# A change to a kernel

A Trainium2 kernel in raw Bass. Each change is traced through the code before it is run; then its result is given, and at the end why.

## The inputs

From the reference program:

~~~python
kernel_name = 'mk_seq_postln_d2_jaxref_r8_2af678'
~~~

The reference program's inputs, by name, type and shape:

~~~text
L0_attn_u: float32 [8, 256, 256]
L0_attn_Wq: float32 [256, 256]
L0_attn_bq: float32 [256]
L0_attn_Wk: float32 [256, 256]
L0_attn_bk: float32 [256]
L0_attn_Wv: float32 [256, 256]
L0_attn_bv: float32 [256]
L0_attn_convq_w: float32 [256, 1, 3]
L0_attn_convq_b: float32 [256]
L0_attn_convk_w: float32 [256, 1, 3]
L0_attn_convk_b: float32 [256]
L0_attn_ssm_kernel: float32 [256, 256]
L0_attn_D_skip: float32 [256]
L0_attn_Wo: float32 [256, 256]
L0_attn_bo: float32 [256]
L0_ffn_ln1_w: float32 [256]
L0_ffn_ln2_w: float32 [256]
L0_ffn_Wq: float32 [256, 256]
L0_ffn_Wk: float32 [256, 256]
L0_ffn_Wv: float32 [256, 256]
L0_ffn_Wo: float32 [256, 256]
L0_ffn_A: float32 [256, 16]
L0_ffn_B: float32 [16, 1024]
L0_ffn_W_in_base: float32 [1024, 256]
L0_ffn_W_up_base: float32 [1024, 256]
L0_ffn_W_down: float32 [256, 1024]
L1_attn_Wq: float32 [256, 256]
L1_attn_Wk: float32 [256, 256]
L1_attn_Wv: float32 [256, 256]
L1_attn_Wo: float32 [256, 256]
L1_ffn_gate_w: float32 [64, 256]
L1_ffn_experts_w1: float32 [64, 176, 256]
L1_ffn_experts_w2: float32 [64, 256, 176]
L1_ffn_shared_gate_up: float32 [704, 256]
L1_ffn_shared_down: float32 [256, 352]
~~~

## The kernel

This version passes the check below. Parts that the changes do not touch are left out, as marked.

~~~python
from contextlib import ExitStack
import numpy as np
import concourse.bass as bass
from concourse import mybir
P = 128
NB, L, D = 8, 256, 256
KT = D // P
TT = L // P
NT = NB * TT
HEADS, HD = 16, 16
PAIR = 2 * HD
GROUPS = P // PAIR
F_MLP = 1024
FT = F_MLP // P
R_MOD = 16
# ... lines 16 to 24 left out
QUADS = CHUNKS // 4
# ... lines 26 to 32 left out
NFFT = 2 * L
FREQ_TILES = L // P
# ... lines 35 to 47 left out
CST = {"ident": 0, "iota": 128, "region": 192, "parts": 256, "chunk": 259, "token": 261, "heads": 261 + TT, "gather": 261 + TT + P,
# ... lines 49 to 52 left out
def constants():
    p = np.arange(P)
    c = np.zeros((P, CST_N), np.float32)
    c[:, 0:128] = np.eye(P)
    c[:, 128:192] = np.arange(E_N)
    c[:, 192:256] = np.arange(E_N) * CAP + P
    for n, groups in enumerate(((0, 4, 6), (1, 5, 7), (2,))):
        c[:, 256 + n] = np.isin(p // R_MOD, groups)
    for k in range(2):
        at = 2 * p + k
        chunk = np.where(at < CHUNKS, at % STREAMS * STREAM + at // STREAMS, CHUNKS)
# ... lines 64 to 66 left out
        c[:, CST["former"] + 2 + k] = np.where(begins, 0, E_N)
    c[:, 261:261 + TT] = (np.arange(TT) * P + p[:, None]) * TOPK
    c[:, CST["heads"]:CST["heads"] + P] = p[:, None] // HD == p[None, :] // HD
    c[:, CST["gather"]:CST["gather"] + P] = (p[:, None] % PAIR < HD) & (p[:, None] % HD == p[None, :] % R_MOD)
    blank = np.full((E_N + SPARE + 1, P, XW - D), -1, np.float32)
    blank[:, :, 0] = PAIRS + np.arange((E_N + SPARE + 1) * P).reshape(-1, P)
    b = np.zeros((P, CSB_N), np.float32)
    b[:, 0:128] = np.eye(P)
    b[:, 128:256] = 1
    b[:, 256:384] = p[:, None] < p[None, :]
# ... lines 77 to 100 stand in the diff
    q_parts = nc.dram_tensor("q_parts", (3, P, KT * L), BF16, kind="Internal").ap()
    k_parts = nc.dram_tensor("k_parts", (5, P, KT * L), BF16, kind="Internal").ap()
    y_rows = nc.dram_tensor("y_rows", (Y_ROWS, D), F32, kind="Internal").ap()
    with ExitStack() as ctx:
        def sb(name, shape, dt=F32):
            return ctx.enter_context(nc.sbuf_tensor(name, shape, dt))
        def sem(name):
            return ctx.enter_context(nc.semaphore(name))
        bank = ctx.enter_context(nc.psum_tensor("bank", [P, 8, 512], F32))
        cst, csb = sb("cst", [P, CST_N]), sb("csb", [P, CSB_N], BF16)
        ident, iota, region = cst[:, 0:128], cst[:, 128:192], cst[:, 192:256]
        part_of, chunk_no, token_row = cst[:, 256:259], cst[:, 259:261], cst[:, 261:261 + TT]
        same_head, gather = cst[:, CST["heads"]:CST["heads"] + P], cst[:, CST["gather"]:CST["gather"] + P]
        former_no, kept = cst[:, CST["former"]:CST["former"] + 2], cst[:, CST["former"] + 2:CST["former"] + 4]
# ... lines 115 to 121 stand in the diff
        b_w = {n: sb(f"b_w{n}", [P, KT, D]) for n in "qkv"}
        b_wo = sb("b_wo", [P, KT, D])
        b_a = sb("b_a", [P, KT, P])
        w_in, w_up = sb("w_in", [P, KT, F_MLP]), sb("w_up", [P, KT, F_MLP])
        w_down = sb("w_down", [P, FT, D])
# ... lines 127 to 130 left out
        X = sb("X", [P, NT, D])
        TOPW = sb("TOPW", [P, NT, TOPK])
        uT = sb("uT", [P, KT, L])
# ... lines 134 to 139 stand in the diff
        Yre, Yim = pr[0], pr[2]
        z = sb("z", [P, KT, L])
        xn = v_sb
# ... lines 143 to 146 left out
        for s, r in (("A", bank[:, 5, :].rearrange("p (a b) -> p a b", a=TT)), ("B", att), ("D", bank[:, 6, :].rearrange("p (a b) -> p a b", a=TT)),
                     ("R", None), ("F", qc)):
            nrm[s] = dict(r=r, st=sb(f"st{s}", [P, TT, 6]), mv=sb(f"mv{s}", [P, TT, 2]), v=sb(f"v{s}", [P, TT]),
                          y=sb(f"y{s}", [P, TT]), var=f"n_var{s}", inv=f"n_inv{s}")
# ... lines 151 to 153 left out
        xnT = kc
        part = {n: products[:, 2 * i:2 * i + 2].rearrange("p n f d -> p (n f d)").bitcast(BF16)[:, 0:3 * KT * L]
                .rearrange("p (n k l) -> p n k l", n=3, k=KT) for i, n in enumerate("qk")}
        rest = {"q": z, "k": kvT}
        stack = {n: sb(f"stack_{n}", [P, HEADS // KT, KT, L], BF16) for n in "qk"}
# ... lines 159 to 169 left out
        b_b, b_rest = (actT[:, n * FT // 2:(n + 1) * FT // 2, :].rearrange("p a b -> p (a b)") for n in range(2))
# ... lines 171 to 173 left out
        woa = vh[:, :, 0:P]
# ... lines 175 to 187 left out
        zeros = sgt
        spare = sb("spare", [P, 2])
        ce, cb, co, crow = (sb(n, [P, 2]) for n in ("ce", "cb", "co", "crow"))
# ... lines 191 to 197 stand in the diff
        def again(rows, a, b):
            for t in dead:
                if t[1] + a * b <= t[0].shape[1]:
# ... lines 201 to 210 left out
        yg = [t[:].rearrange("p a b -> p (a b)")[:, 0:TOPK * D].rearrange("p (k d) -> p k d", k=TOPK) for t in (w_in, w_up, actT)]
        yg.append(products[:].rearrange("p n f d -> p (n f) d")[:, 0:TOPK, :])
        ON_PE = TOPK - 1
        diag = [stack[n][:].rearrange("p h k l -> p (h k l)").bitcast(F32)[:, t * ON_PE * P:(t + 1) * ON_PE * P]
                .rearrange("p (k c) -> p k c", k=ON_PE) for n in "qk" for t in range(2)]
        ids, choice, found = sb("ids", [P, STREAMS], I32), sb("choice", [P, STREAMS]), sb("found", [P, 4, TOPK])
# ... lines 217 to 224 stand in the diff
            "d_rank d_pos d_dest d_copied d_scat d_sg d_sgt d_sact d_sd d_base "
            "ch_a ch_b ch_d ch_r ch_f r_tab r_row r_table r_fill "
            "m_w0 m_x0 m_w1 m_x1 m_w2 m_x2 m_w3 m_x3 m_ids ch_m r_spot r_all m_xT m_xT_out m_h m_hs m_y m_y_out m_st0 m_st1 m_st2 m_st3 "
            "f_ld0 f_ld1 f_ld2 f_ld3 f_st0 f_st1   f_diag f_sum f_r f_out n_varF n_invF").split()}
        def need(eng, name, value):
            if isinstance(value, int) and value <= 0:
                return
            eng.wait_ge(S[name], value)
        def first(b):
            return isinstance(b, int) and b == 0
        def alone(eng):
            if eng.engine == nc.vector.engine:
                eng.memset(spare[:, 0:1], 0.0)
            else:
                eng.tensor_tensor(spare[:, 1:2], ones_row[:, 0:1], ones_row[:, 1:2], ALU.mult).then_inc(S["p_spare"], 1)
# ... lines 240 to 251 left out
                self.wait()
        ORDER = {
            "fill": {
# ... lines 255 to 281 stand in the diff
                "act": """u0 u1 D1 u2 D2k u3 u4 u5 u6 u7 u8 u9 D4 u10 S0 u11 S1 u12 D4m S2 u13 u14 B6a B6b f0 f1 f2 f3 f4 f5 f6 f7""",
                "dve": """u0 u1 u2 u3 u4 D2v u5 D2w u6 u7 D3n u8 u9 D3o u10 S0 u11 S1 u12 D4m S2 D4t SD B6b f0 D4k f1 f2 f3 D5p f4 D4w D5h f5 f6 f7 L8_0 L8_1""",
                "pool": """u1 G0 u2 G1 u3 G2 u4 G3 u5 G4 u6 G5 u7 G6 D3n u8 G7 u9 G8 u10 G9 u11 G10 u12 G11 D6 H0 H1 LB_0 H2 H3 LB_1""",
            },
            "last": {
                "pe": """E1_0 E2k_0 E2x_0 E1_1 E2q_0 E2k_1 E3_0 E2x_1 E2q_1 E4_0 E3_1 E4l_0 E4_1 E4l_1 E5_0 S0 S1 E5_1 S2 DTb SDa SDb""",
                "act": """E1_0 E2k_0 E1_1 E2k_1 E4_0 E4m_0 E4_1 E4m_1 S0 S1 S2""",
                "dve": """E2v_0 E2w_0 E3n_0 E2v_1 E3o_0 E2w_1 E3n_1 E4m_0 E3o_1 E4t_0 E4k_0 E4m_1 E5p_0 E4t_1 E4k_1 E5h_0 E5p_1 DTa DTb E5h_1 DTe S0 S1 S2 D4w SD""",
                "pool": """H4 H5 H6 H7 ED_0 H8 H9 ED_1 H10 H11 D6""",
            },
        }
        LAG = {"Z": -1, "A": 0, "C": 0, "B": 1, "D": 2, "G": 3, "H": 2, "E": 2, "L": 1}
        STAGE = {"u": "B", "f": "B", "S": "D"}
        def turns(eng, who, parts):
            def turn(it, kind="turn"):
                for name in ORDER[kind][who].split():
                    b = it - LAG[STAGE.get(name[0], name[0])]
                    if isinstance(b, int) and not 0 <= b < NB:
                        continue
                    parts[name](b)
            turn(-1, "fill")
            turn(0, "first")
            turn(1, "second")
            turn(2)
            with eng.Fori(3, NB - 1) as it:
                turn(it)
            turn(NB - 1)
            turn(NB, "last_but_one")
            turn(NB + 1, "last")
# ... lines 311 to 358 left out
        def unit_heads(u):
            if u < GROUPS:
                return [(u, eh, par) for eh in range(KT) for par in range(2)]
            return [((u - GROUPS) // KT, (u - GROUPS) % KT, par) for par in range(2)]
        block = ctx.enter_context(nc.Block())
        def psum(n, a=0, b=512):
            return bank[:, n, a:b]
        def psum3(n):
            return bank[:, n, :].rearrange("p (a b) -> p a b", a=2)
# ... lines 368 to 372 left out
        def halves_of(n):
            return bank[:, n, 0:2 * P].rearrange("p (a b) -> p a b", a=2)
        @block.sync
# ... lines 376 to 389 stand in the diff
            for n in "qkvo":
                sp.dma_start(d_w[n][:], d[f"d_w{n}"]).then_inc(S["ld_d"], 16)
            sp.dma_start(X[:, TT:, :], u[:, TT:, :]).then_inc(S["ld_d"], 16)
            sp.dma_start(gate_w[:], d["gate_w"]).then_inc(S["ld_d"], 16)
            sp.dma_start(sh_gu[:], d["sh_gu"]).then_inc(S["ld_d"], 16)
            sp.dma_start(sh_dn[:, 0:2, :], d["sh_dn"][0:256].rearrange("(k p) n -> p k n", p=P)).then_inc(S["ld_d"], 16)
            sp.dma_start(sh_dn[0:SH_I - 256, 2, :], d["sh_dn"][256:SH_I]).then_inc(S["ld_d"], 16)
            def next_uT(b):
                sp.wait_ge(S["a_q"], b)
                n = slice(b, b + 1) if isinstance(b, int) else bass.ds(b, 1)
                sp.dma_start(uT[:], d["uT"][n].rearrange("o p k l -> p (o k) l")).then_inc(S["ld_uT"], 16)
# ... lines 401 to 441 left out
            sp.wait_ge(S["set_pool"], 1)
# ... lines 443 to 481 left out
        def _(pool):
            for t in (q_sb, k_sb):
# ... lines 484 to 488 left out
            pool.memset(zeros[:], 0.0).then_inc(S["set_pool"], 1)
            pool.wait_ge(S["ld_vec"], 16)
            pool.wait_ge(S["ld_ssm"], 48)
            pool.tensor_tensor(ssm[0:1, 0, :], ssm[0:1, 0, :], mixed[0:1, :], ALU.add).then_inc(S["set_skip"], 1)
            def A3(b):
                if first(b):
                    pool.wait_ge(S["a_X"], 2)
                    pool.wait_ge(S["ld_u"], 32)
                else:
                    pool.wait_ge(S["a_pr"], b + 1)
                    pool.tensor_tensor(Yre, pr[0], pr[1], ALU.subtract).then_inc(S["a_Y"], 1)
                    pool.tensor_tensor(Yim, pr[2], pr[3], ALU.add).then_inc(S["a_Y"], 1)
                if isinstance(b, int) and b == 1:
# ... lines 502 to 507 stand in the diff
                def part(b):
                    pool.wait_ge(S["b_rec"], b * UNITS + u + 1)
                    p = prob[:, u % PROBS, :].rearrange("p (h k) -> p h k", k=w)
                    r = rec[:, u, 0:n].rearrange("p (h o) -> p h o", o=1).broadcast_to([P, n, w])
                    pool.tensor_tensor(p, p, r, ALU.mult).then_inc(S["b_scaled"], 1)
                return part
            def inverse_root(which):
                m = nrm[which]
                def part(b):
                    pool.wait_ge(S[m["var"]], b + 1)
                    pool.tensor_tensor(m["y"][:], m["v"][:], minus_half[:], ALU.pow).then_inc(S[m["inv"]], 1)
                return part
            def root_half(which, tt):
                m, at = nrm[which], slice(tt, tt + 1)
                def part(b):
                    pool.wait_ge(S[m["var"]], b + 1 + tt)
                    pool.tensor_tensor(m["y"][:, at], m["v"][:, at], minus_half[:, at], ALU.pow).then_inc(S[m["inv"]], 1)
                return part
            def C2v(b):
                for i, n in enumerate("qk"):
                    pool.wait_ge(S["b_second"], b * 2 + i + 1)
                    pool.tensor_tensor(part[n][:, 2], rest[n][:], part[n][:, 1], ALU.subtract).then_inc(S["b_third"], 1)
            def C2h(b):
# ... lines 531 to 538 left out
            def D6(b):
                if first(b):
# ... lines 541 to 544 left out
                if isinstance(b, int) and b == NB - 1:
                    pool.wait_ge(S["p_spare"], NB)
# ... lines 547 to 551 left out
                else:
                    ones = ones_row[:, 0:1].rearrange("p (t o) -> p t o", o=1).broadcast_to([P, TT, XW])
                    pool.tensor_tensor(x3_copy[:], x3_row[:], ones, ALU.mult).then_inc(S["d_copied"], 1)
            def scatter(n):
                def part(b):
                    if n == 0:
                        need(pool, "p_spare", b + 1)
                        pool.wait_ge(S["d_copied"], b + 1)
# ... lines 560 to 566 stand in the diff
                need(pool, "p_spare", c.no + NB + 1)
                pool.wait_ge(S["m_ids"], c.no + 1)
                late = isinstance(c.no, int) and c.no >= QUADS - 2
                pool.wait_ge(S["m_y_out"], 2 * c.no + (1 if late else 2))
                alone(pool)
                for k in range(4):
                    if late and k == 2:
# ... lines 574 to 585 left out
        def _(pe):
            def project(out, w, x):
                for eh in range(KT):
                    for kt in range(KT):
# ... lines 590 to 600 stand in the diff
            def turn_tiles(out, x):
                for a in range(2):
                    for b in range(2):
                        t = turn(out[:, b * 256 + a * P:b * 256 + (a + 1) * P], x[:, a, b * P:(b + 1) * P])
                return t
# ... lines 606 to 610 left out
            def A1k(b):
                if first(b):
                    pe.wait_ge(S["set_pool"], 1)
                    idle(5, 7)
                pe.wait_ge(S["ld_uT"], b * 16 + 16)
                if first(b):
                    pe.wait_ge(S["ld_ak"], 16)
                need(pe, "b_rest", b * 2)
                project(psum(5), a_w["k"], uT).then_inc(S["a_k"], 1)
            def A1v(b):
                if first(b):
                    pe.wait_ge(S["ld_av"], 16)
                need(pe, "b_v_out", b)
                project(psum(4), a_w["v"], uT).then_inc(S["a_v"], 1)
            def A1q(b):
                if first(b):
                    pe.wait_ge(S["ld_aq"], 16)
                else:
                    pe.wait_ge(S["a_k_out"], b + 1)
                project(psum(3 if first(b) else 5), a_w["q"], uT).then_inc(S["a_q"], 1)
            def A2(b):
# ... lines 632 to 667 stand in the diff
                            for kt in range(KT):
                                mm = pe.matmul(psum(1, eh * P, (eh + 1) * P), b_wo[:, kt, eh * P:(eh + 1) * P],
                                               b_a[:, kt, :], start=(kt == 0), stop=(kt == KT - 1))
                        mm.then_inc(S["set_fold"], 1)
                return A4
# ... lines 673 to 680 stand in the diff
                        for et in range(KT):
                            mm = pe.matmul(psum(1, dh * D + et * P, dh * D + (et + 1) * P), b_w["v"][:, et, dh * P:(dh + 1) * P],
                                           woa[:, et, :], start=True, stop=True)
                    mm.then_inc(S["set_fold"], 1)
            def C1(b):
                if first(b):
                    idle(11, 7)
                pe.wait_ge(S["b_xn"], b + 1)
                pe.wait_ge(S["a_r"], b + 1)
                turn_tiles(psum(5), xn).then_inc(S["b_hT"], 1)
            def C2(b):
                if first(b):
                    idle(2, 7)
                pe.wait_ge(S["b_h1"], b + 1)
                pe.wait_ge(S["a_z"], b * 2 + 2)
                project(psum(4), b_w["q"], h1T).then_inc(S["b_q"], 1)
                pe.wait_ge(S["b_xT"], b + 1)
                project(psum(5), b_w["k"], h1T).then_inc(S["b_k"], 1)
            def C2v(b):
                pe.wait_ge(S["b_rest"], b * 2 + 1)
                if first(b):
                    pe.wait_ge(S["set_fold"], 4)
                by_token(psum(4), h1T, b_wvo).then_inc(S["b_v"], 1)
# ... lines 704 to 762 left out
            def B6b(b):
                pe.wait_ge(S["b_mixed"], b + 1)
                pe.matmul(psum(1, 0, L), gather, mixed[:], start=True, stop=True).then_inc(S["b_mod"], 1)
            def mlp(f):
                def part(b):
                    if f == 0 and first(b):
                        pe.wait_ge(S["ld_mlp"], 48)
                        pe.wait_ge(S["set_dve"], 8)
# ... lines 771 to 782 left out
            def B8(b):
# ... lines 784 to 871 left out
            def D1(b):
                pe.wait_ge(S["b_x2"], b + 1)
                need(pe, "d_pos", b)
                turn_tiles(psum(6), x2).then_inc(S["d_xT"], 1)
            def D2(b):
                if first(b):
                    pe.wait_ge(S["ld_d"], 144)
# ... lines 879 to 886 left out
            def D3(b):
                pe.wait_ge(S["d_vh"], b + 1)
                by_token(psum(6), vh, d_w["o"]).then_inc(S["d_o"], 1)
            def D4(b):
                pe.wait_ge(S["d_x3"], b + 1)
                turn_tiles(psum(7), x3).then_inc(S["d_x3T"], 1)
# ... lines 893 to 933 left out
            def DTb(b):
# ... lines 935 to 1004 left out
        def _(act):
            act.dma_start(a_w["v"][:], d["a_wv"]).then_inc(S["ld_av"], 16)
            act.dma_start(vec[:], d["vec"]).then_inc(S["ld_vec"], 16)
            act.dma_start(cst[:], d["cst"]).then_inc(S["ld_cst"], 16)
            act.dma_start(csb[:], d["csb"]).then_inc(S["ld_cst"], 16)
            def column(name, kt):
                return vec[:, VEC[name] + kt:VEC[name] + kt + 1]
            act.wait_ge(S["ld_vec"], 16)
            act.wait_ge(S["set_pool"], 1)
            act.activation(th[:, 0:1], ones_row[:, 0:1], ACT.Identity)
            def biased(n, dst, at, bank_no, used):
                def part(b):
                    bk = 3 if n == "q" and first(b) else bank_no
                    act.wait_ge(S[f"a_{n}"], b + 1)
                    need(act, used, b)
                    for eh in range(KT):
                        i = act.activation(dst[:, eh, at:at + L], psum(bk, eh * L, (eh + 1) * L), ACT.Identity,
                                           bias=column("b" + n, eh))
                    i.then_inc(S[f"a_{n}_out"], 1)
                return part
            def A2(b):
                act.wait_ge(S["a_kvT"], b + 1)
                need(act, "b_third", b * 2)
                need(act, "a_X", b * 2)
                act.activation(kvT[:], psum3(5), ACT.Copy).then_inc(S["a_kvT_out"], 1)
            def C1(b):
# ... lines 1031 to 1037 left out
            def C2(b):
# ... lines 1039 to 1042 left out
            def C2v(b):
# ... lines 1044 to 1073 left out
            def B6b(b):
# ... lines 1075 to 1095 left out
            def E1(tt):
                def part(b):
                    act.wait_ge(S["d_xT"], b + 1 + tt)
                    need(act, "d_q", b)
                    act.activation(half(x2T, tt), halves_of(EVEN[tt]), ACT.Copy).then_inc(S["d_xT_out"], 1)
                return part
            def E2k(tt):
                def part(b):
                    act.wait_ge(S["d_k_ps"], b + 1 + tt)
                    need(act, "d_kv", b)
                    act.activation(half(d_k, tt), halves_of(ODD[tt]), ACT.Copy, scale=float(D) ** 0.5 / L).then_inc(S["d_k_out"], 1)
                return part
            def E4(tt):
                def part(b):
                    act.wait_ge(S["d_x3T"], b + 1 + tt)
                    need(act, "d_sg", b * 3)
                    act.activation(half(x3T, tt), halves_of(ODD[tt]), ACT.Copy).then_inc(S["d_x3T_out"], 1)
# ... lines 1113 to 1118 left out
            def D4m(b):
# ... lines 1120 to 1123 left out
            def shared(n):
                w = SH_TILES[n][1]
                def part(b):
                    act.wait_ge(S["d_sg"], b * 3 + n + 1)
                    if n == 0 and first(b):
                        act.wait_ge(S["r_fill"], 64)
                    need(act, "d_sact", b * 3 + n)
# ... lines 1131 to 1137 stand in the diff
            def silu(c):
                for j in range(2):
                    act.wait_ge(S["m_h"], 2 * c.no + j + 1)
# ... lines 1141 to 1144 left out
            def collect(c):
                s = c.slot(YG)
                if first(c.no):
# ... lines 1148 to 1174 left out
        def _(dve):
# ... lines 1176 to 1197 left out
            dve.wait_ge(S["ld_vec"], 16)
            dve.wait_ge(S["ld_cst"], 32)
            dve.wait_ge(S["set_pool"], 1)
            def conv(n, src, dst):
                def part(b):
                    if n == "k":
                        ca.start(b)
                        need(dve, "b_h2", b)
                    else:
                        need(dve, "a_x1", b)
                    dve.wait_ge(S[f"a_{n}_out"], b + 1)
                    for eh in range(KT):
                        i = dve.tensor_scalar(dst[:, eh, :], src[:, eh, 2:2 + L], col(f"c{n}w", eh, 3, 2), col(f"c{n}b", eh),
                                              ALU.mult, ALU.add)
                    ca.link(i)
                    for j in (1, 0):
                        for eh in range(KT):
                            i = dve.scalar_tensor_tensor(dst[:, eh, :], src[:, eh, j:j + L], col(f"c{n}w", eh, 3, j),
                                                         dst[:, eh, :], ALU.mult, ALU.add)
                        if j == 1:
                            ca.link(i)
                    i.then_inc(S[f"a_{n}c"], 1)
                    if n == "k":
                        dve.wait_ge(S["a_kc"], b + 1)
                        dve.wait_ge(S["a_v_out"], b + 1)
                        need(dve, "a_kvT", b)
                        dve.tensor_tensor(kv[:], kc[:], v_sb[:], ALU.mult).then_inc(S["a_kv"], 1)
                return part
            def A3(b):
                if first(b):
                    dve.wait_ge(S["set_pe"], 3)
                    for n, t in enumerate((tabA, tabB, tabD)):
                        i = dve.tensor_copy(t[:], psum3(n))
                    i.then_inc(S["set_dve"], 1)
                    dve.wait_ge(S["set_dve"], 1)
                dve.wait_ge(S["a_X"], b * 2 + 2)
                for n, left in (("q", 16), ("k", 32)):
                    need(dve, f"st_{n}w", b * left)
                need(dve, "a_y", b * 2)
                for n, (bk, tab) in enumerate(((4, tabA), (5, tabB), (4, tabB), (5, tabD))):
                    i = dve.tensor_tensor(pr[n], psum3(bk), tab[:], ALU.mult)
                i.then_inc(S["a_pr"], 1)
                if first(b):
                    dve.wait_ge(S["a_pr"], 1)
                    dve.tensor_tensor(Yre, pr[0], pr[1], ALU.subtract).then_inc(S["a_Y"], 1)
                    dve.tensor_tensor(Yim, pr[2], pr[3], ALU.add).then_inc(S["a_Y"], 1)
            cs = Chain(dve, "set_dve", 0)
            def split_b(b):
                if first(b):
                    dve.wait_ge(S["ld_b"], 128)
                    cs.k = 1
                    cs.link(dve.tensor_copy(b_part[0], b_b))
                    cs.link(dve.tensor_tensor(b_rest, b_b, b_part[0], ALU.subtract))
            def split_rest(b):
                if first(b):
                    cs.link(dve.tensor_copy(b_part[1], b_rest))
                    cs.link(dve.tensor_tensor(b_part[2], b_rest, b_part[1], ALU.subtract))
            def stack_b(b):
                if first(b):
# ... lines 1257 to 1276 stand in the diff
                m = nrm["A"]
                ca.start(b, 4)
                dve.tensor_tensor(m["r"], psum3(5), slots(X, b), ALU.add).then_inc(S["a_r"], 1)
                dve.wait_ge(S["a_r"], b + 1)
                moments(ca, m).then_inc(S["n_varA"], 1)
            def A5o(b):
                dve.wait_ge(S["n_invA"], b + 1)
                scaled(nrm["A"], {tt: slot(b, tt) for tt in range(TT)}).then_inc(S["a_x1"], 1)
            def A6(b):
                dve.wait_ge(S["a_x1"], b + 1)
# ... lines 1287 to 1292 left out
                dve.scalar_tensor_tensor(nrm["R"]["v"][:], ms[:], RMS_EPS, psum3(5)[:, :, 0], ALU.add, ALU.max).then_inc(S["n_varR"], 1)
            def A6o(b):
                dve.wait_ge(S["n_invR"], b + 1)
                for tt in range(TT):
                    i = dve.tensor_scalar(xn[:, tt, :], slot(b, tt), nrm["R"]["y"][:, tt:tt + 1], None, ALU.mult)
                i.then_inc(S["b_xn"], 1)
            def C1(b):
                if first(b):
                    dve.wait_ge(S["set_fold"], 3)
                    dve.tensor_copy(b_wvo[:], psum3(1)).then_inc(S["set_fold"], 1)
            def C2(b):
# ... lines 1304 to 1324 left out
            def B6(b):
# ... lines 1326 to 1332 left out
                dve.tensor_tensor(m_stack[last], mh[last], m_stack[last], ALU.subtract).then_inc(S["b_mh"], 1)
# ... lines 1334 to 1343 left out
            def B8(b):
# ... lines 1345 to 1350 left out
                moments(cbn, m).then_inc(S["n_varB"], 1)
                dve.wait_ge(S["n_invB"], b + 1)
# ... lines 1353 to 1362 left out
            def L8(tt):
                r = d_kv[:, tt, :]
                def part(b):
                    dve.wait_ge(S["b_dn"], b + 1 + tt)
                    dve.scalar_tensor_tensor(r, slot(b, tt), 2.0, psum(DOWN[tt], 0, D), ALU.mult, ALU.add).then_inc(S["b_r"], 1)
                    dve.wait_ge(S["b_r"], b + 1 + tt)
                    moments_half(cbn, nrm["B"], tt, r).then_inc(S["n_varB"], 1)
                    dve.wait_ge(S["n_invB"], b + 1 + tt)
# ... lines 1371 to 1374 left out
            def E2v(tt):
                def part(b):
# ... lines 1377 to 1381 left out
                    dve.tensor_tensor(halves_of(EVEN[tt]), half(d_k, tt), halves_of(EVEN[tt]), ALU.mult).then_inc(S["d_kv"], 1)
# ... lines 1383 to 1387 left out
            def E2w(tt):
                def part(b):
                    dve.wait_ge(S["d_q"], b + 1 + tt)
                    need(dve, "d_o", b)
                    if tt == 0:
                        dve.tensor_tensor(half(vh, 0), halves_of(ODD[0]), half(d_cs, 0), ALU.mult).then_inc(S["d_vh"], 1)
# ... lines 1394 to 1399 left out
            def E3n(tt):
                r = psum(EVEN[tt], 0, D)
                def part(b):
                    dve.wait_ge(S["d_o"], b + 1 + tt)
                    dve.wait_ge(S["b_x2"], b + 1 + tt)
                    dve.tensor_tensor(r, r, x2[:, tt, :], ALU.add).then_inc(S["d_r"], 1)
                    dve.wait_ge(S["d_r"], b + 1 + tt)
                    moments_half(cd, nrm["D"], tt, r).then_inc(S["n_varD"], 1)
                return part
            def E3o(tt):
                def part(b):
                    dve.wait_ge(S["n_invD"], b + 1 + tt)
# ... lines 1412 to 1441 left out
            def E5p(tt):
                def part(b):
                    dve.wait_ge(S["d_rank"], b + 1 + tt)
                    dve.tensor_tensor(pos[:, tt, :], psum(EVEN[tt], 2 * E_N, 3 * E_N), region, ALU.add).then_inc(S["d_pos"], 1)
# ... lines 1446 to 1469 left out
            def D2w(b):
# ... lines 1471 to 1473 left out
            def D3(b):
# ... lines 1475 to 1477 left out
                dve.tensor_tensor(m["r"], psum3(6), x2[:], ALU.add).then_inc(S["d_r"], 1)
                dve.wait_ge(S["d_r"], b + 1)
                moments(cd, m).then_inc(S["n_varD"], 1)
            def D3o(b):
                dve.wait_ge(S["n_invD"], b + 1)
# ... lines 1483 to 1485 left out
            def D4m(b):
                dve.wait_ge(S["d_lg"], b + 1)
                dve.tensor_reduce(nlg[:], psum(6, 0, TT * E_N).rearrange("p (t e) -> p t e", t=TT), AX, ALU.max, negate=True).then_inc(S["d_max"], 1)
            def D4t(b):
# ... lines 1490 to 1499 left out
            def D4k(b):
# ... lines 1501 to 1510 left out
            def D4w(b):
# ... lines 1512 to 1525 left out
            def D5p(b):
# ... lines 1527 to 1532 left out
            def D5h(b):
# ... lines 1534 to 1545 left out
            def SD(b):
# ... lines 1547 to 1551 left out
            def DTa(b):
# ... lines 1553 to 1568 left out
                cr.link(dve.tensor_tensor(cb[:], chunk_no, cb[:], ALU.subtract))
                cr.link(dve.scalar_tensor_tensor(co[:], cb[:], float(P), co[:], ALU.mult, ALU.add))
                cr.link(dve.scalar_tensor_tensor(crow[:], ce[:], float(CAP), co[:], ALU.mult, ALU.add))
                cr.step(dve.tensor_scalar(ctab[:, 1:4:2], crow[:], float(P), None, ALU.add))
# ... lines 1573 to 1580 left out
            def DTb(b):
                dve.wait_ge(S["r_row"], 1)
                for k in range(2):
                    dve.tensor_copy(table[:, k * 2 * P:(k + 1) * 2 * P], bank[0:1, 0, k * 2 * P:(k + 1) * 2 * P]).then_inc(S["r_table"], 1)
            def DTe(b):
                dve.wait_ge(S["r_all"], 1)
                cr.link(dve.tensor_copy(expert_of.rearrange("p (c k) -> p k c", k=2), psum3(6)[:, :, 0:P]))
# ... lines 1588 to 1594 stand in the diff
                        **{f"S{n}": shared(n) for n in range(3)}, "SD": SD})
            for ch, more in ((ca, 0), (cbn, 2), (cd, 11)):
                assert ch.k == ch.per + more, (ch.name, ch.k, ch.per)
            cm = Chain(dve, "ch_m", 1)
# ... lines 1599 to 1619 left out
            def result(c):
                for j in range(2):
# ... lines 1622 to 1624 left out
                    dve.tensor_copy(yc[s], bank[:, to:to + 2, 0:D]).then_inc(S["m_y_out"], 1)
# ... lines 1626 to 1628 left out
            def add_last(c):
# ... lines 1630 to 1636 left out
                dve.tensor_tensor(m["r"][:, h, :], m["r"][:, h, :], psum(s, 0, D), ALU.add).then_inc(S["f_r"], 1)
# ... lines 1638 to 1645 left out
def layouts(x):
# ... lines 1647 to 1667 left out
    a["b_wo"], a["b_a"], a["b_b"] = tiles(x["L0_ffn_Wo"]), tiles(np.tile(x["L0_ffn_A"], (1, P // R_MOD))), np.tile(x["L0_ffn_B"], (P // R_MOD, 1))
# ... lines 1669 to 1692 left out
~~~

## The check

Each version is built for the chip and then run in the instruction-level simulator with its race detector on. The run must end, and the outputs must be finite and agree with the reference within bounds. A version can fail by a data race, a semaphore race, a deadlock, NaN or inf, wrong values, a read of memory that it has not written, or a refusal by the build. The simulator fills memory that was never written with NaN and refuses most reads of bytes that still belong to an earlier tile.

## Change 1, to the kernel above

~~~diff
--- before.py
+++ after.py
@@ -77,24 +77,24 @@
     tri = np.where(p[None, :] <= p[:, None], 0, NEG)
     b[:, 384:512] = tri
     t = np.arange(L)[:, None]
-    f = np.arange(L)[None, :]
-    w = 2 * np.pi * ((t * f) % NFFT) / NFFT
-    re, im = np.cos(w), -np.sin(w)
-    sign = 1.0 - 2.0 * (np.arange(L) % 2)
-    im_packed = im.copy()
-    im_packed[:, 0] = sign
-    re_nyq = re[:, :P].copy()
-    re_nyq[:, 0] = sign
-    fwd = np.concatenate([re, im_packed, im[:, :P], re_nyq], 1)
-    fwd = fwd.reshape(KT, P, 6 * P).transpose(1, 0, 2)
-    weight = np.where(np.arange(L) == 0, 1.0, 2.0)[:, None] / NFFT
-    ire = weight * re.T
-    iim = weight * im.T
-    iim[0] = sign / NFFT
-    inv = np.concatenate([ire, iim], 0).reshape(2 * FREQ_TILES, P, L).transpose(1, 0, 2)
+    even, odd = 2 * p[None, :], 2 * p[None, :] + 1
+    packed = np.where(even == 0, L, even)
+    def angle(f):
+        return 2 * np.pi * ((t * f) % NFFT) / NFFT
+    long = np.concatenate([np.cos(angle(even)), np.cos(angle(odd)), -np.sin(angle(even)), -np.sin(angle(odd)), np.cos(angle(packed))], 1)
+    long[:, 2 * P] = 0
+    long[:, 4 * P + 1:] = long[:, 1:P]
+    long = long.reshape(KT, P, 5 * P).transpose(1, 0, 2)
+    def half_angle(f):
+        return np.pi * (((2 * t[0:P] + 1) * f) % (2 * NFFT)) / NFFT
+    fold = np.stack([np.cos(half_angle(even)), np.cos(half_angle(odd)), -np.sin(half_angle(packed)), -np.sin(half_angle(odd))], 1)
+    weight = np.full((P, 4, 1), 2.0 / NFFT)
+    weight[0, 0], weight[0, 2] = 1.0 / NFFT, 1.0 / NFFT
+    unfold = weight * fold.transpose(2, 1, 0)
     return {
         "blank": blank, "cst": c, "csb": b.astype(mybir.dt.np(BF16)),
-        "fwd": np.ascontiguousarray(fwd, np.float32), "inv": np.ascontiguousarray(inv, np.float32),
+        "long": np.ascontiguousarray(long, np.float32), "fold": np.ascontiguousarray(fold, np.float32),
+        "unfold": np.ascontiguousarray(unfold, np.float32),
     }
 def build(nc, d):
     x_rows = nc.dram_tensor("x_rows", (X_ROWS, XW), F32, kind="Internal").ap()
@@ -115,7 +115,8 @@
         identb, onesb, beforeb = csb[:, 0:128], csb[:, 128:256], csb[:, 256:384]
         masks = [csb[:, 384:512].rearrange("p (o k) -> p o k", o=1).broadcast_to([P, n, P]) for n in (4, 2)]
         vec = sb("vec", [P, VEC_N])
-        fwd, inv = sb("fwd", [P, KT, 6 * P]), sb("inv", [P, 2 * FREQ_TILES, L])
+        long = sb("long", [P, KT, 5 * P])
+        fold, unfold = sb("fold", [P, 4, P]), sb("unfold", [P, 4, P])
         ssm = sb("ssm", [P, KT, D])
         a_w = {n: sb(f"a_w{n}", [P, KT, D]) for n in "qkvo"}
         bo = sb("bo", [P, D])
@@ -134,6 +135,7 @@
         q_sb, k_sb = sb("q_sb", [P, KT, L + 2]), sb("k_sb", [P, KT, L + 2])
         v_sb, qc, kc = sb("v_sb", [P, KT, L]), sb("qc", [P, KT, L]), sb("kc", [P, KT, L])
         kv, kvT = sb("kv", [P, KT, L]), sb("kvT", [P, TT, D])
+        folded, behind = k_sb[:, :, 2:], kv[:, :, 0:P]
         tabA, tabB, tabD = (sb(n, [P, FREQ_TILES, D]) for n in ("tabA", "tabB", "tabD"))
         products = sb("products", [P, 4, FREQ_TILES, D])
         pr = [products[:, n] for n in range(4)]
@@ -191,7 +193,7 @@
         ef, ctab, table = sb("ef", [P, 2]), sb("ctab", [P, 6]), gs[0:1].rearrange("p a b -> p (a b)").bitcast(I32)
         scr = h1T[:].rearrange("p a b -> p (a b)")[:, 0:6 * E_N].rearrange("p (n e) -> p n e", n=6)
         cn, cum, pad_e = scr[:, 3], scr[:, 4], scr[:, 5]
-        dead = [[t[:].rearrange("p a b -> p (a b)"), 0] for t in (w_in, w_up, w_down, fwd, inv, products.rearrange("p n f d -> p (n f) d"),
+        dead = [[t[:].rearrange("p a b -> p (a b)"), 0] for t in (w_in, w_up, w_down, long, fold, unfold, products.rearrange("p n f d -> p (n f) d"),
                                                                  prob[:].rearrange("p n (a b) -> p (n a) b", a=4), probT[:].rearrange("p n j q -> p (n j) q"), actT,
                                                                  v1[:].rearrange("p t h c -> p t (h c)"), x3_copy, ssm, a_w["q"], a_w["k"], a_w["v"], a_w["o"],
                                                                  b_w["q"], b_w["k"], b_w["v"], tabA, tabB, tabD, b_wo, b_wvo, b_a, kc, h2T, x2, x2T, d_kv, d_cs, *d_w.values())]
@@ -217,8 +219,8 @@
         spot = mk[:].rearrange("p t e -> p (t e)").bitcast(BF16).rearrange("p (t c) -> p t c", t=TT)
         expert_of = gt[:, 0, :]
         S = {n: sem(n) for n in (
-            "ld_vec ld_mlp p_spare n_varA n_varB n_varD n_varR n_invA n_invB n_invD n_invR ld_u ld_uT ld_cst set_skip ld_ak ld_av ld_aq ld_ssm ld_b ld_d set_pool set_dve set_pe set_fold ub "
-            "a_q a_k a_v a_q_out a_k_out a_v_out a_qc a_kc a_kv a_kvT a_kvT_out a_X a_pr a_Y a_y a_z a_o a_r a_x1 "
+            "ld_vec ld_mlp p_spare n_varA n_varB n_varD n_varR n_invA n_invB n_invD n_invR ld_u ld_uT ld_cst set_skip ld_fold ld_ak ld_av ld_aq ld_ssm ld_b ld_d set_pool set_dve set_pe set_fold ub "
+            "a_q a_k a_v a_q_out a_k_out a_v_out a_qc a_kc a_kv a_fold a_kvT a_kvT_out a_X a_pr a_Y a_y a_ab a_z a_o a_r a_x1 "
             "b_xn b_hT b_h1 b_h2 b_xT b_q b_k b_v b_first b_rest b_second b_third st_qw st_kw st_half st_q st_k b_v_out b_s b_max b_exp b_rec b_scaled b_pT b_pT_out b_pv b_mixed "
             "b_mod b_tanh b_mh b_gu b_gt b_act b_dn b_r b_x2 "
             "d_xT d_xT_out d_q d_k_ps d_v d_k_out d_kv d_vh d_o d_r d_x3 d_x3T d_x3T_out d_lg d_max d_ex d_mask "
@@ -255,27 +257,27 @@
                 "pe": """Z1k Z1v Z2""",
                 "act": """Z1k Z1v Z2""",
                 "dve": """Zk""",
-                "pool": """""",
+                "pool": """Zf""",
             },
             "first": {
                 "pe": """A3a A3b A1q A4a A4b A5 C1 C2 C2v Z1k Z1v Z1q""",
                 "act": """A1q C1 C2 C2v Z1k Z1v Z1q""",
-                "dve": """A3p Aq A4y A4z A3s A5n A5o A6n A6o C1 A3t C1s C2 Zk Zq""",
-                "pool": """A3p A5n A6n C2v C2h""",
+                "dve": """A3p Aq A4y A3s A5n A5o A6n A6o C1 A3t C1s C2 Zk Zq""",
+                "pool": """A3p A5n A6n C2v C2h Zf""",
             },
             "second": {
                 "pe": """A2 A3a A3b u0 u1 u2 u3 u4 A4a A4b u5 u6 A5 u7 u8 u9 u10 u11 u12 u13 u14 u15 B6c B6b C1 f0 f1 C2 f2 f3 f4 f5 C2v f6 Z1k f7 Z1v Z1q B8 Z2""",
                 "act": """A2 u0 u1 u2 u3 u4 u5 u6 u7 u8 u9 u10 u11 u12 u13 u14 B6a B6b C1 f0 f1 C2 f2 f3 C2v f4 f5 f6 Z1k f7 Z1v Z1q Z2""",
-                "dve": """A3p u0 u1 u2 u3 u4 u5 A4y A4z u6 u7 A5n u8 u9 A5o u10 A6n u11 A6o u12 B6b C1 f0 f1 C2 f2 f3 f4 f5 f6 f7 Zk Zq B8""",
-                "pool": """A3p u1 u2 u3 u4 u5 u6 u7 A5n u8 u9 u10 A6n u11 u12 C2v C2h B8""",
+                "dve": """A3p u0 u1 u2 u3 u4 u5 A4y u6 u7 A5n u8 u9 A5o u10 A6n u11 A6o u12 B6b C1 f0 f1 C2 f2 f3 f4 f5 f6 f7 Zk Zq B8""",
+                "pool": """A3p u1 u2 u3 u4 u5 u6 u7 A5n u8 u9 u10 A6n u11 u12 C2v C2h Zf B8""",
             },
             "turn": {
                 "pe": """u0 A3a u1 D1 A3b u2 D2k u3 D2x u4 D2q A4a u5 D3 u6 A4b u7 u8 A5 D4 u9 u10 S0 u11 S1 D4l u12 S2 u13 u14 SDa u15 B6c B6b C1 SDb f0 f1 f2 C2 D5 f3 C2v
                         f4 f5 f6 f7 Z1k Z1v Z1q B8 Z2""",
                 "act": """u0 D1 u1 u2 D2k u3 u4 u5 u6 u7 u8 D4 u9 u10 S0 u11 S1 D4m u12 S2 u13 u14 B6a B6b C1 f0 f1 f2 C2 C2v f3 f4 f5 f6 Z1k f7 Z1v Z1q Z2""",
-                "dve": """u0 u1 u2 A3p u3 u4 D2v D2w u5 u6 D3n A4y u7 A4z D3o u8 u9 A5n u10 S0 A5o u11 A6n S1 D4m u12 A6o S2 B6b D4t SD C1 f0 D4k f1 f2 D5p C2 f3 f4 D4w D5h f5
+                "dve": """u0 u1 u2 A3p u3 u4 D2v D2w u5 u6 D3n u7 A4y D3o u8 u9 A5n u10 S0 A5o u11 A6n S1 D4m u12 A6o S2 B6b D4t SD C1 f0 D4k f1 f2 D5p C2 f3 f4 D4w D5h f5
                         f6 Zk f7 Zq B8""",
-                "pool": """G0 u1 u2 G1 A3p u3 u4 G2 G3 G4 u5 u6 G5 D3n u7 G6 u8 G7 G8 A5n u9 u10 G9 G10 u11 A6n u12 C2v G11 D6 C2h B8""",
+                "pool": """G0 u1 u2 G1 A3p u3 u4 G2 G3 G4 u5 u6 G5 D3n u7 G6 u8 G7 G8 A5n u9 u10 G9 G10 u11 A6n u12 C2v G11 D6 C2h Zf B8""",
             },
             "last_but_one": {
                 "pe": """u0 u1 D1 u2 u3 D2k D2x u4 D2q u5 u6 D3 u7 u8 u9 D4 u10 S0 u11 S1 u12 D4l S2 u13 u14 SDa SDb u15 B6c B6b f0 f1 f2 f3 f4 D5 f5 f6 f7 L8""",
@@ -376,14 +378,15 @@
         def _(sp):
             sp.dma_start(uT[:], d["uT"][0]).then_inc(S["ld_uT"], 16)
             sp.dma_start(a_w["k"][:], d["a_wk"]).then_inc(S["ld_ak"], 16)
-            sp.dma_start(fwd[:], d["fwd"]).then_inc(S["ld_ssm"], 16)
+            sp.dma_start(long[:], d["long"]).then_inc(S["ld_ssm"], 16)
             sp.dma_start(ssm[:], d["ssm"]).then_inc(S["ld_ssm"], 16)
             sp.dma_start(mixed[0:1, :], d["skip"]).then_inc(S["ld_ssm"], 16)
+            sp.dma_start(fold[:], d["fold"]).then_inc(S["ld_fold"], 16)
             sp.dma_start(a_w["q"][:], d["a_wq"]).then_inc(S["ld_aq"], 16)
             u = d["u"].rearrange("b (t p) d -> p (b t) d", p=P)
             sp.dma_start(X[:, 0:TT, :], u[:, 0:TT, :]).then_inc(S["ld_u"], 16)
             sp.dma_start(bo[:], d["bo"]).then_inc(S["ld_u"], 16)
-            for t, n in ((inv, "inv"), (a_w["o"], "a_wo"), (b_wo, "b_wo"), (b_a, "b_a"), (b_b, "b_b"), *((b_w[n], f"b_w{n}") for n in "qkv")):
+            for t, n in ((unfold, "unfold"), (a_w["o"], "a_wo"), (b_wo, "b_wo"), (b_a, "b_a"), (b_b, "b_b"), *((b_w[n], f"b_w{n}") for n in "qkv")):
                 sp.dma_start(t if n == "b_b" else t[:], d[n]).then_inc(S["ld_b"], 16)
             for t, n in ((w_in, "w_in"), (w_up, "w_up"), (w_down, "w_down")):
                 sp.dma_start(t[:], d[n]).then_inc(S["ld_mlp"], 16)
@@ -502,6 +505,12 @@
                     pool.wait_ge(S["ld_d"], 144)
                 pool.tensor_tensor(slots(X, b), slots(X, b), bo[:].rearrange("p (o n) -> p o n", o=1).broadcast_to([P, TT, D]),
                                    ALU.add).then_inc(S["ub"], 1)
+            def Zf(b):
+                pool.wait_ge(S["a_kv"], b + 1)
+                need(pool, "a_kvT", b)
+                early, late = kv[:, :, 0:P], kv[:, :, L - 1:P - 1:-1]
+                pool.tensor_tensor(folded[:, :, 0:P], early, late, ALU.add).then_inc(S["a_fold"], 1)
+                pool.tensor_tensor(folded[:, :, P:L], early, late, ALU.subtract).then_inc(S["a_fold"], 1)
             def unit(u):
                 w = P if u < GROUPS else L
                 n = 512 // w
@@ -560,7 +569,7 @@
                         alone(pool)
                     place(x3_copy, n)
                 return part
-            turns(pool, "pool", {"A3p": A3, "C2v": C2v, "C2h": C2h, "D6": D6, "D3n": inverse_root("D"), "A5n": inverse_root("A"), "A6n": inverse_root("R"),
+            turns(pool, "pool", {"A3p": A3, "Zf": Zf, "C2v": C2v, "C2h": C2h, "D6": D6, "D3n": inverse_root("D"), "A5n": inverse_root("A"), "A6n": inverse_root("R"),
                          "B8": inverse_root("B"), **{f"{g}{n}": scatter(n) for n in range(TT * TOPK) for g in "GH"},
                          **{f"{n}_{tt}": root_half(n[-1], tt) for n in ("LB", "ED") for tt in range(TT)}, **{f"u{u + 1}": unit(u) for u in range(UNITS)}})
             def spread(c):
@@ -590,11 +599,14 @@
                         mm = pe.matmul(out[:, eh * L:(eh + 1) * L], w[:, kt, eh * P:(eh + 1) * P], x[:, kt, :],
                                        start=(kt == 0), stop=(kt == KT - 1))
                 return mm
+            def token_tile(out, x, w, tt):
+                for kt in range(KT):
+                    mm = pe.matmul(out[:, tt * D:(tt + 1) * D], x[:, kt, tt * P:(tt + 1) * P], w[:, kt, :],
+                                   start=(kt == 0), stop=(kt == KT - 1))
+                return mm
             def by_token(out, x, w):
                 for tt in range(TT):
-                    for kt in range(KT):
-                        mm = pe.matmul(out[:, tt * D:(tt + 1) * D], x[:, kt, tt * P:(tt + 1) * P], w[:, kt, :],
-                                       start=(kt == 0), stop=(kt == KT - 1))
+                    mm = token_tile(out, x, w, tt)
                 return mm
             def turn(out, x):
                 return pe.transpose(out, x, ident)
@@ -632,36 +644,38 @@
                 if first(b):
                     pe.wait_ge(S["ld_cst"], 32)
                     pe.wait_ge(S["set_skip"], 1)
-                    for n, tile0, tile1 in ((0, 0, 1), (1, 4, 3), (2, 5, 1)):
+                    for n, tile0, tile1 in ((0, 0, 1), (1, 2, 3), (2, 4, 1)):
                         for ft, m in enumerate((tile0, tile1)):
                             for kt in range(KT):
-                                mm = pe.matmul(psum(n, ft * D, (ft + 1) * D), fwd[:, kt, m * P:(m + 1) * P], ssm[:, kt, :],
+                                mm = pe.matmul(psum(n, ft * D, (ft + 1) * D), long[:, kt, m * P:(m + 1) * P], ssm[:, kt, :],
                                                start=(kt == 0), stop=(kt == KT - 1))
                         mm.then_inc(S["set_pe"], 1)
-                pe.wait_ge(S["a_kv"], b + 1)
+                pe.wait_ge(S["a_fold"], b * 2 + 2)
                 pe.wait_ge(S["a_k_out" if first(b) else "a_q_out"], b + 1)
-                turn_tiles(psum(5), kv).then_inc(S["a_kvT"], 1)
+                turn_tiles(psum(5), folded).then_inc(S["a_kvT"], 1)
             def forward(part):
                 def A3(b):
                     if part == 0:
                         pe.wait_ge(S["a_kvT_out"], b + 1)
                         pe.wait_ge(S["a_v_out"], b + 1)
-                    for n in range(part * FREQ_TILES, (part + 1) * FREQ_TILES):
-                        for kt in range(KT):
-                            mm = pe.matmul(psum(4 + part, (n % 2) * D, (n % 2 + 1) * D), fwd[:, kt, n * P:(n + 1) * P],
-                                           kvT[:, kt, :], start=(kt == 0), stop=(kt == KT - 1))
+                    if first(b):
+                        pe.wait_ge(S["ld_fold"], 16)
+                    for n in range(FREQ_TILES):
+                        mm = pe.matmul(psum(4 + part, n * D, (n + 1) * D), fold[:, part * FREQ_TILES + n, :],
+                                       kvT[:, (n + part) % 2, :], start=True, stop=True)
                     mm.then_inc(S["a_X"], 1)
                 return A3
             def inverse(dh):
                 def A4(b):
                     if dh == 0 and first(b):
                         pe.wait_ge(S["ld_b"], 128)
-                    for n in range(2 * FREQ_TILES):
-                        y = Yre if n < FREQ_TILES else Yim
-                        if dh == 0 and n % FREQ_TILES == 0:
-                            pe.wait_ge(S["a_Y"], b * 2 + 1 + n // FREQ_TILES)
-                        mm = pe.matmul(psum(4 + dh, 0, L), y[:, n % FREQ_TILES, dh * P:(dh + 1) * P],
-                                       inv[:, n, :], start=(n == 0), stop=(n == 2 * FREQ_TILES - 1))
+                    for i, y in enumerate((Yre, Yim)):
+                        if dh == 0:
+                            pe.wait_ge(S["a_Y"], b * 2 + 1 + i)
+                        for n in range(FREQ_TILES):
+                            side = (n + i) % 2
+                            mm = pe.matmul(psum(4 + dh, side * P, (side + 1) * P), y[:, n, dh * P:(dh + 1) * P],
+                                           unfold[:, i * FREQ_TILES + n, :], start=(i == 0), stop=(i == 1), skip_group_check=True)
                     mm.then_inc(S["a_y"], 1)
                     if dh == 1 and first(b):
                         for eh in range(KT):
@@ -673,8 +687,10 @@
             def A5(b):
                 if first(b):
                     idle(2, 7)
-                pe.wait_ge(S["a_z"], b * 2 + 2)
-                by_token(psum(5), z, a_w["o"]).then_inc(S["a_o"], 1)
+                for tt in range(TT):
+                    pe.wait_ge(S["a_z"], b * 2 + 1 + tt)
+                    mm = token_tile(psum(5), z, a_w["o"], tt)
+                mm.then_inc(S["a_o"], 1)
                 if first(b):
                     pe.wait_ge(S["set_fold"], 2)
                     for dh in range(KT):
@@ -1131,7 +1147,7 @@
                     act.activation(sgt[0:w, :], bank[0:w, spread_of(b, n), 0:L], ACT.Tanh, scale=0.5).then_inc(S["d_sgt"], 1)
                 return part
             turns(act, "act", {**{f"{n}_{tt}": make(tt) for tt in range(TT) for n, make in (("E1", E1), ("E2k", E2k), ("E4", E4), ("E4m", E4m))},
-                               "Z1k": biased("k", k_sb, 2, 5, "a_kc"), "Z1v": biased("v", v_sb, 0, 4, "a_kv"), "Z1q": biased("q", q_sb, 2, 5, "a_qc"), "A1q": biased("q", q_sb, 2, 5, "a_qc"), "A2": A2,
+                               "Z1k": biased("k", k_sb, 2, 5, "a_kvT"), "Z1v": biased("v", v_sb, 0, 4, "a_kv"), "Z1q": biased("q", q_sb, 2, 5, "a_qc"), "A1q": biased("q", q_sb, 2, 5, "a_qc"), "A2": A2,
                         "Z2": A2, "C1": C1, "C2": C2, "C2v": C2v, "B6a": B6a, "B6b": B6b, "D1": D1, "D2k": D2, "D4": D4, "D4m": D4m,
                         **{f"u{u}": unit(u) for u in range(UNITS + BEHIND)}, **{f"f{f}": mlp(f) for f in range(FT)},
                         **{f"S{n}": shared(n) for n in range(3)}})
@@ -1257,20 +1273,24 @@
                     cs.link(dve.tensor_scalar(b_stack[:], b_part[0], part_of[:, 0:1], None, ALU.mult))
                     for n in (1, 2):
                         cs.link(dve.scalar_tensor_tensor(b_stack[:], b_part[n], part_of[:, n:n + 1], b_stack[:], ALU.mult, ALU.add))
-            def gated(eh):
-                def A4(b):
-                    if eh == 0:
-                        dve.wait_ge(S["a_qc"], b + 1)
-                        need(dve, "b_third", b * 2 - 1)
-                        need(dve, "a_o", b)
-                    dve.wait_ge(S["a_y"], b * 2 + eh + 1)
-                    dve.tensor_tensor(z[:, eh, :], psum(4 + eh, 0, L), qc[:, eh, :], ALU.mult).then_inc(S["a_z"], 1)
-                    if eh == 1 and first(b):
-                        dve.wait_ge(S["set_fold"], 1)
-                        dve.tensor_tensor(woa, psum(1, 0, KT * P).rearrange("p (k r) -> p k r", k=KT),
-                                          same_head.rearrange("p (o r) -> p o r", o=1).broadcast_to([P, KT, P]), ALU.mult
-                                          ).then_inc(S["set_fold"], 1)
-                return A4
+            def A4(b):
+                dve.wait_ge(S["a_qc"], b + 1)
+                need(dve, "b_third", b * 2 - 1)
+                need(dve, "a_o", b)
+                dve.wait_ge(S["a_y"], b * 2 + 2)
+                even, odd = bank[:, 4:6, 0:P], bank[:, 4:6, P:L]
+                dve.tensor_copy(behind, odd).then_inc(S["a_ab"], 1)
+                dve.wait_ge(S["a_ab"], b * 3 + 1)
+                dve.tensor_tensor(odd, even, behind, ALU.subtract).then_inc(S["a_ab"], 1)
+                dve.tensor_tensor(even, even, behind, ALU.add).then_inc(S["a_ab"], 1)
+                dve.wait_ge(S["a_ab"], b * 3 + 3)
+                dve.tensor_tensor(z[:, :, 0:P], even, qc[:, :, 0:P], ALU.mult).then_inc(S["a_z"], 1)
+                dve.tensor_tensor(z[:, :, L - 1:P - 1:-1], odd, qc[:, :, L - 1:P - 1:-1], ALU.mult).then_inc(S["a_z"], 1)
+                if first(b):
+                    dve.wait_ge(S["set_fold"], 1)
+                    dve.tensor_tensor(woa, psum(1, 0, KT * P).rearrange("p (k r) -> p k r", k=KT),
+                                      same_head.rearrange("p (o r) -> p o r", o=1).broadcast_to([P, KT, P]), ALU.mult
+                                      ).then_inc(S["set_fold"], 1)
             def A5(b):
                 dve.wait_ge(S["a_o"], b + 1)
                 dve.wait_ge(S["ub"], b + 1)
@@ -1588,7 +1608,7 @@
             turns(dve, "dve", {**{f"{n}_{tt}": make(tt) for tt in range(TT) for n, make in
                                   (("L8", L8), ("E2v", E2v), ("E2w", E2w), ("E3n", E3n), ("E3o", E3o), ("E4m", E4m), ("E4t", E4t), ("E4k", E4k),
                                    ("E5p", E5p), ("E5h", E5h))},
-                               "DTa": DTa, "DTb": DTb, "DTe": DTe, "Zq": conv("q", q_sb, qc), "Aq": conv("q", q_sb, qc), "Zk": conv("k", k_sb, kc), "A3p": A3, "A3s": split_b, "A3t": split_rest, "C1s": stack_b, "A4y": gated(0), "A4z": gated(1), "A5n": A5, "A5o": A5o,
+                               "DTa": DTa, "DTb": DTb, "DTe": DTe, "Zq": conv("q", q_sb, qc), "Aq": conv("q", q_sb, qc), "Zk": conv("k", k_sb, kc), "A3p": A3, "A3s": split_b, "A3t": split_rest, "C1s": stack_b, "A4y": A4, "A5n": A5, "A5o": A5o,
                         "A6n": A6, "A6o": A6o, "C1": C1, "C2": C2, **{f"u{u}": unit(u) for u in range(UNITS + 1)},
                         "B6b": B6, **{f"f{f}": mlp(f) for f in range(FT)}, "B8": B8,
                         "D2v": D2, "D2w": D2w, "D3n": D3, "D3o": D3o, "D4m": D4m, "D4t": D4t, "D4k": D4k, "D4w": D4w, "D5p": D5p, "D5h": D5h,
~~~

### Trace

1. Hunks in order.
- Constants: `fwd` and `inv` become `long`, `fold` and `unfold`.
- SBUF: `long` [P,2,640], `fold` and `unfold` [P,4,128]; views `folded` on `k_sb[:, :, 2:]` and `behind` on `kv[:, :, 0:P]`; the `dead` list is updated.
- Semaphores: `ld_fold`, `a_fold`, `a_ab`.
- ORDER: pool gains `Zf`; dve loses `A4z`, and `A4y` moves behind `u7`.
- Sync: loads `long`, `fold` and `unfold`.
- Pool: `Zf` reads `kv` and writes `folded`.
- PE: adds `token_tile`; `A2` uses `long` and `folded`; `forward` uses `fold`; `inverse` writes two column halves of banks 4 and 5; `A5` waits per token tile and writes bank 5.
- Act: `Z1k` is now guarded by `a_kvT`.
- DVE: one `A4` replaces `gated(0)` and `gated(1)`.

2. Space and loads. Per partition, the old tables take 2\*768\*4 + 4\*256\*4 = 10240 bytes. The new ones take 5120 + 2048 + 2048 = 9216, so the total shrinks. `ld_ssm` still counts three DMAs (48) and `ld_b` still counts eight (128). `fold` has its own semaphore, awaited at 16 before its first matmul in `forward`. How `again` fits its blocks into `dead` stands partly in omitted lines and is left there.

3. Does `Zf` overwrite `k_sb` while the convolution still reads it? `conv("k")` waits `a_kc` at b+1 before the multiply that increments `a_kv`, and `Zf(b)` waits `a_kv` at b+1. The last convolution read of `k_sb` is therefore complete. `need(pool, "a_kvT", b)` covers the previous transposes. `folded` is columns 2..257, so pads 0 and 1 survive. `Z1k(b)` rewrites `k_sb` after `a_kvT` reaches b, which is after the transposes read `folded` of b-1. All of this is ordered.

4. Does `behind` collide with `kv`? For b=0, `A4(0)` waits `a_y` at 2. That follows `a_X`, `a_kvT_out`, `a_kvT` and `a_fold` at 2, so Pool has finished reading `kv`. `Zk(1)` rewrites `kv` later on DVE, after the wait for `a_ab` at 3. The same chain holds at b=4 with `a_ab` at 13 and 15, and at b=7 with 22 and 24.

5. Do the new waits deadlock? In "fill", `Zf(0)` waits `a_kv` at 1 from `Zk(0)`, and PE `Z2` waits `a_fold` at 2. In "first", pool runs `A3p` for b=0 and then `Zf` for b=1, and DVE `Zk` comes earlier than any DVE wait on that fold. In "turn", DVE `A4y` needs both inverse halves. PE reaches `A4b` after `u5 D3 u6`, and by `A4y` DVE has already passed `D2w`, `u6` and `u7`. Nothing printed closes a cycle.

6. Operands. `L - 1:P - 1:-1` gives 255 down to 128, which is 128 elements. Pool touches only SBUF. Each DVE `tensor_tensor` in `A4` has one PSUM input: `even` with `behind`, `even` with `qc`, `odd` with `qc`, and at `first(b)` bank 1 with `same_head`. PSUM writes are fp32. The in-place add writes `even`, which the subtract reads, and the wait for 3b+3 covers both results.

7. Forward. For part 0, n=0 uses `kvT[:, 0]` and n=1 uses `kvT[:, 1]`. For part 1 the sides swap. Each region is one complete matmul with start and stop both true, so no partial sum depends on a bit. Even cosines take the sum, odd cosines the difference, and the sines the reverse, which agrees with the half-sample symmetry.

8. Inverse, bank 4 (dh=0). i=0, n=0: side 0, start=True, columns 0..127. i=0, n=1: side 1, start=True, columns 128..255. i=1, n=0: side 1, start=False. i=1, n=1: side 0, start=False. Does the second start disturb side 0? The Trainium skill's PSUM page says a first matmul clears the written bits of the whole 2 KiB bank in its quadrants. Side 0's bits are therefore clear when i=1, n=1 arrives, and it overwrites instead of adding: the `Yre` half on side 0 is lost. `skip_group_check=True` changes no flag. This yields finite wrong values in `even`, on every batch.

9. `A5` against `A4`. For b=0, DVE issues `z[:, :, 0:P] = even * qc`, raising `a_z` to 1, and then `z[:, :, L - 1:P - 1:-1] = odd * qc`, raising it to 2. `odd` is `bank[:, 4:6, P:L]`, hence columns 128..255 of banks 4 and 5. PE `A5(0)` with tt=0 runs `pe.wait_ge(S["a_z"], 1)` and then `token_tile(psum(5), z, a_w["o"], 0)`, which writes `out[:, 0:256]` of bank 5. Does anything hold it until the second multiply has read bank 5? The wait for 2 stands before tt=1 only. The first(b) `idle(2,7)` precedes both waits and names no DVE progress. The removed form waited `b * 2 + 2` before either tile.

10. Overlap: PE writes bank 5, columns 0..255, on all partitions, while DVE may be reading columns 128..255 there. No semaphore orders the pair. The PSUM page also makes a TensorE write beside a VectorE access to the same bank and quadrant a collision, even on disjoint columns. The value 1 is posted exactly as the second multiply comes next in line, so the window opens on each trip: b=4 waits for 9, with the second read posting 10; b=7 waits for 15 and 16.

11. The SBUF side of that wait is sound. Tile 0 reads `z[:, kt, 0:128]`, finished at the first increment, and the second multiply writes columns 128..255. Only the output bank was overlooked. `C2` still waits `b * 2 + 2`.

12. Forecast. Two faults stand. The lost partial sum surfaces only when outputs are compared with the reference. The unordered PE write and DVE read of bank 5 is present at b=0 on every schedule, and a race detector meets it during the run, before any comparison. The expected first failure is the data race on PSUM bank 5, with wrong values behind it.

Verdict before the run: it fails with a data race (chance of passing: 3 in 100).

### Result

The version failed with a data race.

~~~text
PsumBankConflict: PSUM bank conflict (core 0): PE WRITE(bank) and the earlier DVE READ(bank) both use PSUM bank 5, partitions 0-31, and nothing orders them: the earlier instruction is DVE instruction #28 and engine PE is only synchronized with DVE instructions through #27.
Prior Instruction I-6444 : DVE TensorTensor out=[dt.float32@z_set+255:[[512, 128], [256, 2], [-1, 128]]] in=[dt.float32@bank_set+2176:[[4096, 128], [512, 2], [1, 128]], dt.float32@qc_set+255:[[512, 128], [256, 2], [-1, 128]]] op=AluOpType.mult  update:S[a_z]++1
Current Instruction I-2229 :  PE Matmult wait:S[a_z]>=1 out=[dt.float32@bank_set+2560:[[4096, 128], [1, 256]]] in=[dt.float32@a_wo_set:[[512, 128], [1, 256]], dt.float32@z_set:[[512, 128], [1, 128]]] start_tensor_calc=True stop_tensor_calc=False tile_size=(128, 128) tile_position=(0, 0) 
~~~

## Trying a fix

Steps 9 and 10 found it: I-2229 waits `a_z` >= 1 and writes bank 5, while I-6444, DVE #28, reads bank 5 and posts the second increment; PE knows DVE only through #27. Both tiles need 2b+2. Step 8's lost partial sum is mended too.

~~~diff
--- before.py
+++ after.py
@@ -670,11 +670,11 @@
                     if dh == 0 and first(b):
                         pe.wait_ge(S["ld_b"], 128)
-                    for i, y in enumerate((Yre, Yim)):
-                        if dh == 0:
-                            pe.wait_ge(S["a_Y"], b * 2 + 1 + i)
-                        for n in range(FREQ_TILES):
-                            side = (n + i) % 2
+                    for side in range(2):
+                        for i, y in enumerate((Yre, Yim)):
+                            if dh == 0 and side == 0:
+                                pe.wait_ge(S["a_Y"], b * 2 + 1 + i)
+                            n = (side + i) % 2
                             mm = pe.matmul(psum(4 + dh, side * P, (side + 1) * P), y[:, n, dh * P:(dh + 1) * P],
-                                           unfold[:, i * FREQ_TILES + n, :], start=(i == 0), stop=(i == 1), skip_group_check=True)
+                                           unfold[:, i * FREQ_TILES + n, :], start=(i == 0), stop=(i == 1))
                     mm.then_inc(S["a_y"], 1)
                     if dh == 1 and first(b):
@@ -688,8 +688,6 @@
                 if first(b):
                     idle(2, 7)
-                for tt in range(TT):
-                    pe.wait_ge(S["a_z"], b * 2 + 1 + tt)
-                    mm = token_tile(psum(5), z, a_w["o"], tt)
-                mm.then_inc(S["a_o"], 1)
+                pe.wait_ge(S["a_z"], b * 2 + 2)
+                by_token(psum(5), z, a_w["o"]).then_inc(S["a_o"], 1)
                 if first(b):
                     pe.wait_ge(S["set_fold"], 2)
~~~

At 2b+2 both DVE multiplies have completed, so bank 5 is free for either tile. Each side of the inverse now finishes its two matmuls before the next start clears the bank's bits, so both partial sums survive, and the group check stays on. Counts and space are unchanged. The risks left are the refitted `dead` blocks in omitted lines and a later ordering in the looped turn, which the run never reached. Chance of passing: 84 in 100.

The patched version passed the check.

The run confirms that the two hunks together pass; neither was run alone, so the side-by-side regrouping of the inverse is not proven separately, and the patched version was not run on a chip. The wait for 2b+2 cures the conflict. It gives up the early start of tile 0, and in `inverse` the second `Yre` matmul of dh=0 now stands behind the second `a_Y` wait. The folding itself is kept.

## Why change 1 failed

No two engines may use one PSUM bank in the same 32-partition quadrant unless something orders them. The rule comes from the message and from the Trainium skill's PSUM page, by which a chip is harmed too: a collision raises an error, and a colliding read mostly returns wrong data. Before the change, `A5` waited for `b * 2 + 2` ahead of either tile, which kept both multiplies' bank reads before the write.

The trace in hindsight. The forecast of the trace was right: steps 9 and 10 decided it. Step 1 says that `A4y` moves behind `u7`; that holds for "turn" only, since in "second" it still stands before `u6`. Step 5 says "DVE has already passed `D2w`, `u6` and `u7`": `ORDER` places them earlier than `A4y` in DVE's queue, but that they complete rests on left-out lines, and the passing run shows no deadlock. Step 8's second fault was not tested by the failing run, which stopped at the conflict before any comparison of outputs. By the PSUM page the early start on side 1 would clear side 0's bits. The patched version finishes side 0 before side 1 starts, so a cleared bit costs no partial sum; its pass agrees with step 8 but does not test the fault alone.

To carry over. When one semaphore wait is split per tile, check each early tile's output PSUM bank as well as its inputs: every other engine's read or write of that bank, in a quadrant that the tile writes, must be ordered against the tile's write, by the lower wait value or by something else.
